# A change to a kernel

A Trainium2 kernel in Tile. Each change is traced through the code before it is run; then its result is given, and at the end why.

## The kernel

This version passes the check below. Parts that the changes do not touch are left out, as marked.

~~~python
from contextlib import ExitStack, nullcontext
import concourse.bass as bass
import concourse.tile as tile
from concourse import mybir
from concourse.masks import make_identity
from concourse._compat import with_exitstack
F32 = mybir.dt.float32
F32R = mybir.dt.float32r
BF16 = mybir.dt.bfloat16
AF = mybir.ActivationFunctionType
ALU = mybir.AluOpType
AX = mybir.AxisListType
PSUM = bass.MemoryType.PSUM
DRAM = bass.MemoryType.DRAM
S = 112
# ... lines 16 to 22 left out
SWEEPS = ["l0x", "l1s", "l1x", "l1f", "l2x", "l2f", "l3s", "l3x", "l3f"]
PAIRS = [("l0x", "l1s"), ("l1x", "l1f"), ("l2x",), ("l2f", "l3s"), ("l3x", "l3f")]
SPAN = dict(l0x=26, l1s=8, l1x=14, l1f=8, l2x=38, l2f=6, l3s=11, l3x=20, l3f=6)
GB = 2
class Slot:
    def __init__(self, a, r=None, b=None, c=None):
        self.st = [a, r, b, c, None]
class Unit:
    def __init__(self):
        self.atoms, self.slots = [], []
        self.needs = ()
class Weights(dict):
# ... lines 35 to 39 left out
    return passes * max(n, 2 * m) / 2.4
class Kern:
    BUFS = dict(w=8, x=11, xh=4, ki=6, s1=9, sm=32, ot=7, pp2=4, k3=11, h=3, qs=2, k6=5)
    PBUFS = dict(sc=3, ps1=4, acc=1)
    LAGS = dict(
        l0x=[0, 1, 3, 4, 7],
        l1s=[0, 1, 3, 4, 5],
        l1x=[0, 1, 3, 6, 7],
        l1f=[0, 1, 5, 0, 3],
        l2x=[0, 1, 2, 3, 3],
        l2f=[0, 0, 0, 0, 0],
        l3s=[0, 0, 1, 2, 2],
        l3x=[0, 1, 3, 4, 4],
        l3f=[0, 4, 1, 4, 3],
    )
    LEAD = dict(
        l0x=dict(load=11, stats=10, apply=6, cload=11, cstats=8, cut=8, ctrans=5, q=4, k=[2, -2], v=-1),
        l1s=dict(load=5, stats=5, apply=3, q=2, k=2, v=1),
        l1x=dict(load=17, stats=12, apply=10, cload=14, cut=14, q=8, apart=[2, -1], k=4, v=-1, v2=[-2, -4, -6, -7], again=-7),
# ... lines 59 to 65 stand in the diff
    EARLY = 4
    HORIZON = dict(l0x=8, l1s=8, l1x=11, l1f=11, l2x=16, l2f=1, l3s=19, l3x=14, l3f=9)
    PARTS = dict(l0x=3, l1s=3, l1x=3, l1f=6, l2x=3, l2f=3, l3s=2, l3x=1, l3f=4)
    SCTAG = dict(l1x=("ps1", "sc"), l3x=("sc", "sc"))
    TWICE = ()
    SHARE = {
        ("l0x", "copy"): (1, 0, 0), ("l0x", "xn"): (0, 1, 2), ("l0x", "ohi"): (0, 1, 0), ("l0x", "prob"): (0, 1, 7),
        ("l0x", "split"): (0, 1, 1),
        ("l1s", "clip"): (0, 1, 1), ("l1s", "vcopy"): (0, 1, 0), ("l1s", "round"): (0, 1, 1), ("l1s", "rest"): (0, 1, 3),
        ("l1s", "exp4"): (2, 1, 0), ("l1s", "xn"): (0, 1, 2),
        ("l1x", "rest"): (0, 1, 2), ("l1x", "round"): (0, 1, 1), ("l1x", "raw"): (2, 1, 0),
        ("l1x", "ctx"): (1, 1, 0),
        ("l1f", "rest"): (0, 1, 2), ("l1f", "lower"): (0, 1, 2), ("l1f", "raw"): (1, 2, 0), ("l1f", "split"): (0, 1, 2),
        ("l1f", "gate"): (1, 0, 0), ("l1f", "upper"): (0, 2, 1),
        ("l2x", "split"): (1, 1, 0), ("l2x", "vcopy"): (1, 2, 0), ("l2x", "ohi"): (1, 1, 0), ("l2x", "copy"): (2, 1, 0),
        ("l2x", "raw"): (1, 1, 0), ("l2x", "rest"): (0, 1, 1),
        ("l2f", "rest"): (0, 1, 1), ("l2f", "upper"): (0, 1, 1), ("l2f", "relu"): (1, 0, 0),
        ("l3s", "raw"): (2, 1, 0), ("l3s", "qhi"): (1, 2, 0), ("l3s", "prob4"): (0, 1, 2), ("l3s", "copy"): (1, 0, 0),
        ("l3s", "ohi"): (1, 1, 0), ("l3s", "rest"): (0, 1, 3), ("l3s", "vcopy"): (2, 1, 0),
        ("l3x", "raw"): (0, 1, 0), ("l3x", "rest"): (0, 1, 3), ("l3x", "split"): (1, 1, 1), ("l3x", "xn"): (0, 1, 1),
        ("l3x", "ohi"): (1, 1, 0),
        ("l3f", "split"): (1, 1, 0), ("l3f", "relu"): (1, 0, 0), ("l3f", "lower"): (0, 1, 3), ("l3f", "xn"): (0, 1, 1),
        ("l3f", "rest"): (0, 1, 0), ("l3f", "raw"): (3, 1, 0),
    }
    SHARES = dict(
        split=(0, 1, 0), rest=(0, 0, 1), copy=(1, 1, 0), vcopy=(1, 1, 0), norm=(0, 0, 1), prob=(0, 0, 1), prob4=(0, 0, 1), round=(2, 3, 0), gate=(1, 1, 0),
        upper=(1, 0, 0), lower=(0, 0, 1), xn=(0, 1, 0), zero=(0, 0, 1), ctx=(0, 1, 0), crest=(0, 0, 1), wide=(0, 1, 0), qhi=(1, 0, 0), qlo=(0, 0, 1),
        fk=(1, 0, 0), clip=(0, 1, 0),
        raw=(1, 0, 0), ohi=(1, 0, 0), khi=(1, 0, 0), whi=(1, 0, 0), relu=(0, 1, 0), exp4=(1, 0, 0), sq=(1, 0, 0),
    )
    def __init__(self, ctx, tc, A, out, B, sweeps):
        self.tc, self.nc, self.A, self.out, self.B = tc, tc.nc, A, out, B
        self.sweeps = sweeps
        self.uid = 0
        self.cp = ctx.enter_context(tc.tile_pool(name="cp", bufs=1))
        self.wp = ctx.enter_context(tc.tile_pool(name="wp", bufs=1))
        self.sp = ctx.enter_context(tc.tile_pool(name="sp", bufs=1))
        self.pp = ctx.enter_context(tc.tile_pool(name="pp", bufs=1, space=PSUM))
# ... lines 104 to 110 stand in the diff
        make_identity(nc, self.ident)
        self.identb = c("identb", [128, 128], BF16)
        make_identity(nc, self.identb)
        self.nhalf = c("nhalf", [128, 4], F32)
        nc.gpsimd.memset(self.nhalf, -0.5)
        self.magic = c("magic", [128, 1], F32)
        nc.gpsimd.memset(self.magic, MAGIC)
        self.evod = c("evod", [128, 2], F32)
        nc.gpsimd.memset(self.evod, 0.0)
        for e in range(2):
            nc.vector.tensor_reduce(
                self.evod[:, e : e + 1], self.ident.rearrange("p (a b d) -> p a b d", b=2, d=16)[:, :, e, :], AX.XY, ALU.add
            )
        self.biases = c("biases", [128, D], F32R)
        self.parity = c("parity", [128, 2], F32)
        self.pick = c("pick", [128, 8], F32R)
        pick = c("pick_", [128, 8], F32)
        nc.vector.tensor_reduce(pick, self.ident.rearrange("p (n b) -> p n b", b=2)[:, :8, :], AX.X, ALU.add)
# ... lines 129 to 140 left out
    def t(self, shape, dt, tag, bufs=None):
        self.uid += 1
        return self.sp.tile(shape, dt, tag=tag, name=f"{tag}_{self.uid}", bufs=bufs or self.BUFS[tag])
    def ps(self, shape, tag="ps1", dt=F32):
        self.uid += 1
        return self.pp.tile(shape, dt, tag=tag, name=f"{tag}_{self.uid}", bufs=self.PBUFS[tag])
    def dram(self, shape, dt, tag, bufs):
        self.uid += 1
        return self.dp.tile(shape, dt, tag=tag, name=f"{tag}_{self.uid}", bufs=bufs)
# ... lines 150 to 167 left out
    def scale(self, kind, out, in_, by, plus=None):
        e = self.turn(kind)
        if e == 0:
            kw = {} if plus is None else dict(bias=self.magic[: in_.shape[0]] if plus is MAGIC else plus)
            self.nc.scalar.activation(out, in_, AF.Identity, scale=by, **kw)
        elif plus is not None:
            (self.nc.vector if e == 1 else self.nc.gpsimd).tensor_scalar(out, in_, by, plus, ALU.mult, ALU.add)
        elif e == 1:
            self.nc.vector.tensor_scalar(out, in_, by, None, ALU.mult)
        else:
            self.nc.gpsimd.tensor_scalar(out, in_, by, 1.0, ALU.mult, ALU.mult)
# ... lines 179 to 185 left out
    def split(self, src, hi, lo, kinds=("split", "rest")):
        self.copy(kinds[0], hi, src)
        self.eng(kinds[1]).tensor_tensor(lo, src, hi.bitcast(F32), ALU.subtract)
# ... lines 189 to 193 left out
    PARITY = ["L3_xattn_" + p + n for p in "mc" for n in ("wq", "wk", "q_b", "k_b")]
    def vec(self, name, ncol):
        t = self.t([128, ncol], F32, "vec_" + name, 1)
        if name in self.PARITY:
            a = self.A[name].rearrange("(m j d) -> j d m", j=2, d=16)
            for j in range(2):
                self.early.append(lambda j=j: self.nc.sync.dma_start(t[:, j : j + 1], a[j].unsqueeze(2)))
            return t
        self.early.append(lambda: self.nc.sync.dma_start(t, self.A[name].rearrange("(c p) -> p c", p=128)))
        return t
    def vectors(self, n=None):
        while self.early and n != 0:
            if n is None or self.lastq is None:
                self.early.pop(0)()
                continue
            with self.tc.issue_after(self.lastq.ins):
                self.early.pop(0)()
            n -= 1
    BIAS = dict(
        l1s="L1_xattn_a1_bo", l1x="L1_xattn_a2_bo", l1f="L1_xattn_ff_b2", l2x="L2_xattn_bproj", l2f="L2_xattn_b2",
        l3s="L3_xattn_m_proj_b", l3x="L3_xattn_c_proj_b", l3f="L3_xattn_f_b2",
    )
    def load_biases(self):
        nc = self.nc
        self.zeros = self.dram([128, 8 * S], F32, "zeros", 1)
# ... lines 219 to 227 left out
        nc.vector.tensor_scalar(raw, hi.bitcast(F32), self.parity[:, 0:1], None, ALU.mult)
        nc.vector.scalar_tensor_tensor(self.biases, lo, self.parity[:, 1:2], raw, ALU.mult, ALU.add)
# ... lines 230 to 234 left out
    def scalar(self, name):
        t = self.t([128, 1], F32, "s_" + name, 1)
        self.early.append(lambda: self.nc.sync.dma_start(t, self.A[name].partition_broadcast(128)))
        return t
    FIRST = tuple("L0_xattn_" + n for n in ("wk", "wv", "wq"))
    def wtile(self, r, *parts):
# ... lines 241 to 243 left out
        for pi, (key, src, k0, kc, n0, n, *by) in enumerate(parts):
            by = by[0] if by else 1.0
            for q, m in [(q, m) for q in range(kc) for m in range(0, n, 256)]:
                def load(first=pi == 0 and q == 0 and m == 0, o=o, kc=kc, src=src, k=k0 + q, m=m, n0=n0, n=n):
                    if first:
                        self.uid += 1
                        box["w"] = self.wp.tile([128, 2048], F32R, tag="w", name=f"w_{self.uid}", bufs=self.BUFS["w"])
                    v = box["w"][:, o : o + kc * n * 2].rearrange("p (k h n) -> p k h n", k=kc, h=2)
                    a = self.A[src].rearrange("(k p) n -> p k n", p=128)
                    raw = self.t([128, 256], F32, "k3" if src in self.FIRST else "xh")
                    self.lastw = self.nc.sync.dma_start(raw, a[:, k, n0 + m : n0 + m + 256])
                    return v, raw
                def cut(v, raw, q=q, m=m, src=src, key=key, done=q == kc - 1 and m + 256 >= n, by=by):
                    if by != 1.0:
                        self.nc.vector.tensor_scalar(raw, raw, by, None, ALU.mult)
                    hi, lo = v[:, q, 0, m : m + 256], v[:, q, 1, m : m + 256]
                    if src in self.PARITY:
# ... lines 261 to 265 left out
                chunks.append((load, cut))
            o += kc * n * 2
        return chunks
    def rtile(self, r, key, src, kc, n0, n):
        def load():
            self.uid += 1
            v = self.wp.tile([128, kc, n], F32, tag="w", name=f"w_{self.uid}", bufs=self.BUFS["w"])
            self.nc.sync.dma_start(v, self.A[src].rearrange("(k p) n -> p k n", p=128)[:, :, n0 : n0 + n])
# ... lines 274 to 276 left out
        return [(load, cut)]
    def weights(self, s):
        p = "L%s_xattn_" % s[1]
# ... lines 280 to 282 left out
        if s == "l0x":
            at += [self.wtile(r, ("k", p + "wk", 0, 2, 0, 256), ("v", p + "wv", 0, 2, 0, 256))] + wide("q", "wq", 1024) + deep("o", "wo")
        elif s == "l2x":
# ... lines 286 to 289 left out
        elif s[2] in "sx":
            p += {"l1s": "a1_", "l1x": "a2_", "l3s": "m", "l3x": "c"}[s]
            part = lambda z, f=1.0: (z, p + "w" + z, 0, 2, 0, 256, f)
            q = part("q", 0.25 if s[1] == "3" else 1.0)
            if s == "l3x" and self.early_kv():
                at.append(self.wtile(r, q, part("o")))
            else:
                at += [self.wtile(r, q, part("k")), self.wtile(r, part("v"), part("o"))]
            if s == "l1x":
                at += [self.wtile(r, (("v2", i), "L2_xattn_wv", 0, 2, i * 512, 512)) for i in range(2) if self.early_v(2 * i)]
            if s == "l3s" and self.early_kv():
                at.append(self.wtile(r, ("k2", "L3_xattn_cwk", 0, 2, 0, 256), ("v2", "L3_xattn_cwv", 0, 2, 0, 256)))
        elif s == "l1f":
            at += [self.rtile(r, ("1", i), p + "ff_w1", 2, i * 1024, 1024) for i in (1, 0)]
            at.append(self.rtile(r, "2", p + "ff_w2", 8, 0, 256))
# ... lines 305 to 314 left out
    def load_x(self, s, b):
# ... lines 316 to 319 left out
        src = self.A["x"][b] if i == 0 else self.xd[i - 1, b]
        if i == 0 and b >= GB:
            with self.tc.issue_after(self.lastw.ins):
                self.nc.sync.dma_start(x, src)
            return x
        self.later(lambda: self.nc.sync.dma_start(x, src))
        return x
    def later(self, f):
        if self.wait is None:
            f()
        else:
            self.wait.append(f)
# ... lines 332 to 336 left out
    def store_x(self, s, b, x):
# ... lines 338 to 342 left out
        else:
            d = self.dram([S, D], F32, f"xd{b}", 2)
# ... lines 345 to 350 left out
    def square(self, out, x, p):
# ... lines 352 to 356 left out
        st = self.t([p, 6], F32, "sm")
# ... lines 358 to 360 left out
        nc.vector.scalar_tensor_tensor(out, mv[:, 0:1], mv[:, 0:1], mv[:, 1:2], ALU.mult, ALU.add)
# ... lines 362 to 374 left out
    def norm_apply(self, xs, mv, r, g, bias, rms, raw=False):
        nc, gb = self.nc, len(xs)
        W = gb * S
        pst = self.ps([128, 2, W])
        for i in range(gb):
# ... lines 380 to 382 left out
            else:
                self.eng("xn").tensor_scalar(xh, xs[i], mv[:, i, 0:1], r[:S, i : i + 1], ALU.subtract, ALU.mult)
            for k in range(2):
                nc.tensor.transpose(pst[:, k, i * S : (i + 1) * S], xh[:, k * 128 : (k + 1) * 128], self.ident[:S, :S])
        if raw:
            h = self.t([128, 2, W], F32, "h")
# ... lines 389 to 391 left out
        h = self.t([128, 2, 2, W], F32R, "h")
        for k in range(2):
            if bias is None:
                self.scale("raw", h[:, k, 0, :], pst[:, k, :], g[:, k : k + 1])
                nc.vector.scalar_tensor_tensor(
                    h[:, k, 1, :], pst[:, k, :], g[:, k : k + 1], h[:, k, 0, :].bitcast(F32), ALU.mult, ALU.subtract
                )
                continue
            raw = self.t([128, W], F32, "xh")
# ... lines 401 to 403 left out
    def norm_atoms(self, s, b0, gb, st, g, bias, rms=False, raw=False):
        L = self.LEAD[s]
        def load():
            st["x"] = [self.load_x(s, b0 + i) for i in range(gb)]
        def stats():
            st["mv"], st["r"] = self.norm_stats(st["x"], rms)
        def apply():
            st["h"] = self.norm_apply(st["x"], st["mv"], st["r"], g, bias, rms, raw)
        return [(L["load"], 0, load), (L["stats"], 0, stats), (L["apply"], gb * 200, apply)]
    def kept(self, b):
        return self.cd.get(b)
    def early_v(self, qd):
        return qd < self.EARLY and "l1x" in self.sweeps and "l2x" in self.sweeps
    def early_kv(self):
        return "l3s" in self.sweeps and "l3x" in self.sweeps
    def values_atoms(self, s, b, wd, st):
        L = self.LEAD[s]
        r = []
        for qd in [qd for qd in range(4) if self.early_v(qd)]:
            z = {}
            def part(a0, na, qd=qd, z=z):
                if a0 == 0:
                    z["v"] = self.t([TB, 3, 256], F32, "k3")
                w = wd["v2", qd // 2]
                self.v64(lambda k, i: w[:, k, i, (qd % 2) * 256 : (qd % 2) * 256 + 256], st["c"], z["v"], a0, na)
                if a0:
                    d = self.vd[b, qd] = self.dram([TB, 3, 256], F32, f"vd{b}_{qd}", 1)
                    self.later(lambda: self.nc.sync.dma_start(d, z["v"]))
            r.append((L["v2"][qd], mm_cost(256, TB, 12), lambda part=part: part(0, 2)))
            r.append((L["v2"][qd], mm_cost(256, TB, 6), lambda part=part: part(2, 1)))
        return r
    def kv_atoms(self, s, b, wd, kb):
        nc = self.nc
        L = self.LEAD[s]
        st = {}
        def load():
            st["c"] = o = self.t([128, 2, 2, TE], F32R, "k6")
            nc.sync.dma_start(o.bitcast(F32), self.kept(b).bitcast(F32))
        def keep_v(v):
            d = self.v3[b] = self.dram([2, TB, 768], F32, f"v3_{b}", 1)
# ... lines 444 to 446 left out
        return (
            [(L["c2"], 0, load)]
            + self.qk_atoms(L["k2"], lambda: wd["k2"], lambda: lambda k, q: st["c"][:, k, q, :], TE, False, False, kb, None, f"k3_{b}", lambda d: self.k3.update({b: d}))
            + self.v_atoms(L["v2"], lambda: wd["v2"], lambda k, q, a: st["c"][:, k, q, a * TB : (a + 1) * TB], blocks, None, None, keep_v)
        )
    def ctx_atoms(self, s, b, c):
        nc = self.nc
        L = self.LEAD[s]
        def load():
# ... lines 456 to 460 left out
        def cut():
            c["c"] = o = self.t([128, 2, 2, TE], F32R, "k6")
# ... lines 463 to 467 left out
            if s != self.sweeps[-1]:
                d = self.dram([128, 2, 2, TE], F32R, f"cd{b}", 1)
                nc.sync.dma_start(d.bitcast(F32), o.bitcast(F32))
                self.cd[b] = d
        return [(L["cload"], 0, load), (L["cut"], 0, cut)]
    def ctx_norm_atoms(self, s, b, g, c):
        nc = self.nc
        L = self.LEAD[s]
        def load():
            c["cf"] = cf = self.t([TB, 3, D], F32, "k3")
            nc.sync.dma_start(cf, self.A["ctx"][b].rearrange("(a p) d -> p a d", p=TB))
        def stats():
# ... lines 480 to 486 left out
        def apply():
# ... lines 488 to 490 left out
        def trans():
            cf = c["cf"]
            c["c"] = o = self.t([128, 2, 2, TE], F32R, "k6")
            nc.gpsimd.memset(o[:, :, :, T:TE].bitcast(F32), 0.0)
            for k in range(2):
# ... lines 496 to 499 left out
                nc.vector.scalar_tensor_tensor(
                    o[:, k, 1, :T], pst[:, :T], g[:, k : k + 1], o[:, k, 0, :T].bitcast(F32), ALU.mult, ALU.subtract
                )
        return [(L["cload"], 0, load), (L["cstats"], 0, stats), (L["cut"], 0, apply), (L["ctrans"], 600, trans)]
# ... lines 504 to 563 left out
    def q64(self, w, h, W):
        nc = self.nc
        pq = self.ps([128, 2, W])
# ... lines 567 to 569 left out
        hl = self.t([128, 2, 2, W], F32R, "h")
        self.scale("whi", hl[:, :, 0, :], pq, 0.125)
        nc.vector.scalar_tensor_tensor(hl[:, :, 1, :], pq, 0.125, hl[:, :, 0, :].bitcast(F32), ALU.mult, ALU.subtract)
        qs = self.t([128, 4, 2, W], F32R, "qs")
        for j in range(2):
            for o in range(2):
                self.lastq = nc.sync.dma_start(qs[64 * o : 64 * o + 64, j::2, :, :].bitcast(F32), hl[64 * j : 64 * j + 64].bitcast(F32))
# ... lines 577 to 597 left out
    def cross64(self, s, wd, gvec, bvec, gqa, gkv=None):
        nc, B, gb = self.nc, self.B, GB
        W = gb * S
        units = []
        wq = lambda qd: lambda k, i, c: wd["q", qd // 2][:, k, i, (qd % 2) * 256 + c * 128 : (qd % 2) * 256 + c * 128 + 128]
        if gqa:
            wk = lambda qd: lambda k, i, m: wd["k"][:, k, i, m * 128 : m * 128 + 128]
            wv = lambda qd: lambda k, i: wd["v"][:, k, i, :]
        else:
            wk = lambda qd: lambda k, i, m: wd["k", qd // 2][:, k, i, (qd % 2) * 256 + m * 128 : (qd % 2) * 256 + m * 128 + 128]
            wv = lambda qd: lambda k, i: wd["v", qd // 2][:, k, i, (qd % 2) * 256 : (qd % 2) * 256 + 256]
        for b0 in range(0, B, gb):
            g = {}
            cx = [{} for _ in range(gb)]
            for qd in range(4):
                for i in range(gb):
                    units.append(self.unit64(s, b0, i, qd, gb, W, g, cx[i], wd, wq(qd), wk(qd), wv(qd), gqa, gkv, gvec, bvec))
        return units
    def unit64(self, s, b0, i, qd, gb, W, g, cx, wd, wq, wk, wv, gqa, gkv, gvec, bvec):
        nc = self.nc
        L = self.LEAD[s]
        u = Unit()
        st = {}
        bs = slice(i * S, (i + 1) * S)
        first = qd == 0
        kv = st if not gqa else cx
        if first and i == 0:
            u.needs = [b0 + e for e in range(gb)]
            u.atoms += self.norm_atoms(s, b0, gb, g, gvec, bvec, gqa)
        if first:
            u.atoms += self.ctx_norm_atoms(s, b0 + i, gkv, cx) if gqa else self.ctx_atoms(s, b0 + i, cx)
        if i == 0:
            u.atoms.append((L["q"], mm_cost(W, 128, 12), lambda: g.update({("q", qd): self.q64(wq, g["h"], W)})))
# ... lines 631 to 637 left out
        if not gqa or first:
            for m in range(2):
                u.atoms.append((L["k"][m], mm_cost(TE, 128, 6), lambda m=m: kv.update({("k", m): self.k64(wk, cx["c"], m)})))
            if not gqa and self.early_v(qd):
                u.atoms.append((L["vload"], 0, vload))
            else:
                u.atoms.append((L["v"], mm_cost(256, TB, 12), lambda: vproj(0, 2)))
                u.atoms.append((L["v"], mm_cost(256, TB, 6), lambda: vproj(2, 1)))
        def mk(m):
            z = {}
            def a():
                qs = g["q", qd]
                scs = []
                for j in range(2):
                    sc = self.ps([S, 512], "sc")
                    scs.append(sc)
                    hd = 2 * m + j
                    kk = kv["k", qd // 2][:, qd % 2, :] if gqa else kv["k", m][:, j, :]
                    for q in range(2):
                        nc.tensor.matmul(sc[:, :TE], qs[:, hd, q, bs], kk, start=q == 0, stop=q == 1)
                z["p"], z["sm"] = self.softmax(scs, T)
            def b():
                if not gqa:
                    st["pt", m] = self.t([TB, 2, 3 * S], F32, "k3")
                elif m == 0:
                    pt = self.t([TB, 2, 2, 3 * S], F32, "k6")
                    st["pt"], st["pt", 0], st["pt", 1] = pt, pt[:, 0], pt[:, 1]
                self.transpose_p(z["p"], st["pt", m])
            def c():
# ... lines 667 to 670 left out
                for mm in range(1 if gqa else 2):
                    for a in range(3):
                        ta = slice(a * S, (a + 1) * S)
                        for j in range(2):
                            hd = qd if gqa else 2 * mm + j
                            o = av[64 * j : 64 * j + 64]
                            nc.tensor.matmul(
                                o if gqa else o[:, mm, :],
                                vq[:, a, hd * 64 : hd * 64 + 64],
# ... lines 680 to 692 left out
                    self.bias_mm(s, g["acc"])
            for c in range(2):
                ch = 2 * qd + c
                wo = wd["o", ch // 4]
                self.mm3(
                    g["acc"][:, i, :], lambda q: st["ot"][:, q, c, :], lambda q: wo[:, ch % 4, q, :],
                    ch == 0 and i == 0 and s not in self.BIAS, ch == 7 and i == gb - 1,
                )
            if qd == 3 and i == gb - 1:
                self.residual(s, b0, g)
        u.slots[-1].st[4] = proj
        return u
    def residual(self, s, b0, g):
        for e, x in enumerate(g["xr" if s in self.AGAIN else "x"]):
            self.nc.vector.tensor_tensor(x, g["acc"][:, e, :], x, ALU.add)
            self.store_x(s, b0 + e, x)
    def keys_out(self, hl, W, tag, bufs):
        d = self.dram([2, 2, 16, 8, W], F32R, tag, bufs)
# ... lines 711 to 716 stand in the diff
        src = d.rearrange("q j d m n -> (q j d) m n")
        for ti, t in enumerate(ts):
            for u in range(2):
                self.nc.sync.dma_start(t[64 * u : 64 * u + 64].bitcast(F32), src[:, ti * n : (ti + 1) * n, :].bitcast(F32))
        return lambda m: ts[m // n][:, m % n, :]
    def queries_out(self, hl, s):
        ds = self.dqs.setdefault(s, [])
        if len(ds) < 3:
            d = self.dram([GB, 2, 2, 2, 16, 8, S], F32R, f"dq_{s}_{len(ds)}", 1)
            for i in range(GB):
                self.nc.sync.dma_start(d[i].rearrange("z q j d m n -> (z q j d) (m n)").bitcast(F32), self.zeros)
        else:
            d = ds.pop(0)
        ds.append(d)
        for i in range(GB):
            for j in range(2):
                o = d[i, j, :, j].rearrange("q d m n -> (d m) q n")
                self.nc.sync.dma_start(o.bitcast(F32), hl[j][:, :, i * S : (i + 1) * S].bitcast(F32))
        return d
    def queries_in(self, d, i):
        t = self.t([128, 2, 8, S], F32R, "qs")
        for q in range(2):
            src = d[i, :, q].rearrange("z j d m n -> (j d) z (m n)").bitcast(F32)
            for u in range(2):
                o = 64 * q + 32 * u
                self.nc.sync.dma_start(t[o : o + 32].rearrange("p z m n -> p z (m n)").bitcast(F32), src)
        return lambda hd: t[:, hd % 2, hd // 2, :]
    def queries_apart(self, i, c, bs):
        t = self.t([128, 8, S], BF16, "pp2")
        self.nc.gpsimd.tensor_tensor(
            t,
            i[:, c, bs].unsqueeze(1).to_broadcast([128, 8, S]),
            self.own.unsqueeze(2).to_broadcast([128, 8, S]),
            ALU.mult,
# ... lines 751 to 759 left out
    def qk_atoms(self, lead, w, src, W, isq, quant, prm, put, tag=None, keep=None, apart=False):
        nc = self.nc
        z = {}
        def half(c):
            if quant and c == 0:
                both = isq and not apart
                z["i"] = self.t([128, 2, 2, W] if both else [128, 2, W], BF16, "ot" if isq else "ki")
            pq = self.ps([128, W])
            for k in range(2):
                self.mm3(pq, lambda i: w()[:, k, i, c * 128 : (c + 1) * 128], lambda i: src()(k, i), k == 0, k == 1)
            if quant:
                f = self.fkq(pq, prm, [128, W])
                if isq and not apart:
                    for e in range(2):
                        nc.vector.tensor_scalar(z["i"][:, c, e, :], f, -MAGIC, self.evod[:, e : e + 1], ALU.add, ALU.mult)
                else:
                    nc.vector.tensor_scalar(z["i"][:, c, :], f, -MAGIC, None, ALU.add)
            else:
                z["hl", c] = hl = self.t([128, 2, W], F32R, "k3")
                hi, lo = hl[:, 0, :], hl[:, 1, :]
                by = prm[:, c : c + 1]
                self.shift("qhi", hi, pq, by)
                nc.vector.scalar_tensor_tensor(lo, pq, by, hi.bitcast(F32), ALU.add, ALU.subtract)
        def fin():
            if not quant:
# ... lines 785 to 790 stand in the diff
                    keep(d)
                else:
                    put(self.keys_in(d, W))
            elif isq:
                i = z["i"]
                put(i if apart else lambda hd: i[32 * (hd % 8 // 2) : 32 * (hd % 8 // 2) + 32, hd // 8, hd % 2, :])
            else:
                i = z["i"]
                put(lambda hd: i[:, hd // 8, :])
        cost = mm_cost(W, 128, 6)
        return [(lead, cost, lambda: half(0)), (lead, cost, lambda: half(1)), (lead, 0, fin)]
    def v_atoms(self, lead, w, lhs, blocks, inv, put, keep=None):
        nc = self.nc
        z = {}
        nb = len(blocks)
        R = blocks[0][1]
        def part(a0, na):
            if a0 == 0:
                if inv is not None:
# ... lines 810 to 829 left out
        def fin():
            if keep:
                keep(z["v"])
            else:
                put(self.v_of(z["v"], blocks))
        cost = mm_cost(256, R, 6)
        r = [(lead, cost * min(2, nb), lambda: part(0, min(2, nb)))]
        if nb > 2:
            r.append((lead, cost, lambda: part(2, 1)))
        return r + [(lead, 0, fin)]
    def v_of(self, v, blocks):
        return lambda a, hd: v[(hd // 4) % 2][: blocks[a][1], a, 4 * (hd // 8) + hd % 4, :]
    def attn16(self, s, wd, gvec, bvec, quant, self_attn, qb=None, kb=None, vb=None, dl=None):
        B, gb = self.B, GB
        units = []
        for b0 in range(0, B, gb):
            g = {}
            for i in range(gb):
                units.append(self.unit16(s, b0, i, gb, g, wd, quant, self_attn, qb, kb, vb, dl, gvec, bvec))
        return units
    def unit16(self, s, b0, i, gb, g, wd, quant, self_attn, qb, kb, vb, dl, gvec, bvec):
        nc = self.nc
        W = gb * S
        bs = slice(i * S, (i + 1) * S)
        L = self.LEAD[s]
        u = Unit()
        st = {}
        both = int(quant and self_attn)
        apart = quant and not self_attn
        hs = lambda: g["h"]
        if self_attn:
            blocks = [(0, S)]
            lhs = lambda k, q, a: g["h"](k, q)[:, bs]
        else:
            blocks = [(0, 128), (128, 128), (256, T - 256)] if quant else [(a * TB, TB) for a in range(3)]
            lhs = lambda k, q, a: st["c"][:, k, q, blocks[a][0] : blocks[a][0] + blocks[a][1]]
            if quant or not self.early_kv():
                u.atoms += self.ctx_atoms(s, b0 + i, st)
        nb = len(blocks)
        if i == 0:
            u.needs = [b0 + e for e in range(gb)]
            u.atoms += self.norm_atoms(s, b0, gb, g, gvec, bvec)
        wk, wq, wv = (lambda key: lambda: wd[key])("k"), (lambda key: lambda: wd[key])("q"), (lambda key: lambda: wd[key])("v")
        if not self_attn and not quant and self.early_kv():
            b = b0 + i
            def kload():
                st["k"] = self.keys_in(self.k3[b], TE)
            def vload():
                v = [self.t([TB, 3, 8, 32], F32, "k3") for _ in range(2)]
                for q in range(2):
                    nc.sync.dma_start(v[q].rearrange("p a h d -> p (a h d)"), self.v3[b][q])
                st["v"] = self.v_of(v, blocks)
            u.atoms += [(L["kload"], 0, kload), (L["vload"], 0, vload)]
        elif not self_attn:
            cs = lambda: lambda k, q: st["c"][:, k, q, :]
            u.atoms += self.qk_atoms(L["k"], wk, cs, TE, False, quant, dl["ik"] if quant else kb, lambda f: st.update(k=f))
# ... lines 886 to 897 stand in the diff
            u.atoms += self.values_atoms(s, b0 + i, wd, st)
        if s == "l3s" and self.early_kv():
            u.atoms += self.kv_atoms(s, b0 + i, wd, self.kb)
        def av(heads, pt, first, octets, ahead=True):
            if first:
                st["av"] = self.ps([128, 2, S])
            o = st["av"]
            turn = list(enumerate(heads))
            if ahead and nb > 1:
                turn = turn[2:] + turn[:2]
            with self.tc.high_priority(offset=400) if ahead else nullcontext():
                for a in range(nb):
                    for n, hd in turn:
                        r = hd % 4
                        oc = hd // 8 if both else 0
                        odd = hd // 4 % 2
                        nc.tensor.matmul(
                            o[32 * r : 32 * r + 32, oc, :],
                            st["v"](a, hd),
# ... lines 917 to 921 left out
            if octets:
# ... lines 923 to 927 left out
                if quant:
                    self.scale("ohi", hi, o, dl["so"])
                    nc.vector.scalar_tensor_tensor(lo, o, dl["so"], hi.bitcast(F32), ALU.mult, ALU.subtract)
# ... lines 931 to 934 left out
        def pair(pr):
            z = {}
            qd, m = pr // 2, pr % 2
            def a():
                scs = []
                for j in range(2):
                    sc = self.ps([S, 512], self.SCTAG[s][j])
                    scs.append(sc)
                    if quant:
                        hd = 2 * pr + j
                        q, k = st["q", hd // 8][:, hd % 8, :], st["k"](hd)
# ... lines 946 to 948 left out
                z["p"], z["sm"] = self.softmax(scs, T, dl["sc"][:S] if quant else None)
                if quant:
                    z["sm"] = self.times(z["sm"], 2, dl["dw"])
            def r():
                if not quant:
# ... lines 954 to 960 left out
            def b():
                if quant:
# ... lines 963 to 969 left out
            def c():
                if m == 0 or qd % 2 == 0 and s in self.TWICE:
                    return
                for qq in (qd - 1, qd) if s in self.TWICE else (qd,):
                    heads, ocs = range(4 * qq, 4 * qq + 4), [qq // 2] if qq % 2 else []
                    if quant:
                        with self.tc.issue_after(self.mark[s].ins):
                            av(heads, lambda a, r: st["pt", qq][: blocks[a][1], 3 * r + a, :], qq % 2 == 0, ocs, False)
                    else:
                        av(heads, lambda a, r: st["pt", qq, r // 2][:, r % 2, a * S : (a + 1) * S], qq % 2 == 0, ocs)
            return Slot(a, r, b, c)
        def quad(qd):
            z = {}
            heads = [2 * qd, 2 * qd + 1, 8 + 2 * qd, 9 + 2 * qd] if quant else [8 * (qd // 2) + qd % 2 + 2 * i for i in range(4)]
            def a():
                sc = self.ps([S, 4, S], "sc")
                if not quant:
                    nc.tensor.matmul(sc, self.identb[:S, :S], self.mask.unsqueeze(1).to_broadcast([S, 4, S]), start=True, stop=False)
                for j, hd in enumerate(heads):
                    if quant:
# ... lines 990 to 996 stand in the diff
                    z["sm"] = self.times(z["sm"], 4, dl["dw"])
            def r():
                p, rs = z["p"], self.recip(z["sm"], 4)
                if not quant:
                    self.eng("prob4").tensor_tensor(p, p, rs.unsqueeze(2).to_broadcast([S, 4, S]), ALU.mult)
                    return
                z["pq"] = pq = self.t([S, 4, 128], BF16, "s1")
                nc.gpsimd.memset(pq[:, :, S:], 0.0)
                self.quant_p(p, rs, pq[:, :, :S])
            def b():
                if quant:
                    z["pt"] = pt = self.t([128, 4, S], BF16, "s1")
                    nc.sync.dma_start_transpose(pt, z["pq"].rearrange("p h t -> p (h t)"))
                    return
                pst = self.ps([128, 4, S])
                for j in range(4):
                    nc.tensor.transpose(pst[:S, j, :], z["p"][:, j, :], self.ident[:S, :S])
                z["pt"] = self.t([S, 4, S], F32, "pp2")
                self.copy("copy", z["pt"], pst[:S])
            def c():
                pt = z["pt"]
                if quant:
# ... lines 1019 to 1038 left out
        if s in self.AGAIN:
            u.atoms.append((L["again"], 0, lambda: st.update(xr=self.load_x(s, b0 + i))))
        return u
    def ff(self, s, wd, gvec, bvec, b1, glu):
        return [self.unitff(s, b0, GB, wd, gvec, bvec, b1, glu) for b0 in range(0, self.B, GB)]
    def unitff(self, s, b0, gb, wd, gvec, bvec, b1, glu):
        nc = self.nc
        W = gb * S
        L = self.LEAD[s]
# ... lines 1048 to 1050 left out
        u.atoms += self.norm_atoms(s, b0, gb, g, gvec, bvec, raw=glu)
        def up(ch):
            pf = self.ps([128, W])
# ... lines 1054 to 1062 left out
        def gate(c):
            if c == 0:
                g["g"] = self.t([128, 8, W], F32, "qs")
            pf = up(c + 8)
            self.shift("gate", g["g"][:, c, :], pf, b1[:, c + 8 : c + 9])
        if glu:
            for c in range(8):
                u.atoms.append((L["gate"] + 7 - c, mm_cost(W, 0, 8), lambda c=c: gate(c)))
            u.atoms.append((L["gelu"], 0, lambda: nc.scalar.activation(g["g"], g["g"], AF.Gelu)))
        def mk(c):
            z = {}
            def a():
# ... lines 1075 to 1078 left out
                uu = self.t([128, W], F32, "s1")
                if glu:
                    nc.vector.scalar_tensor_tensor(uu, pf, b1[:, c : c + 1], g["g"][:, c, :], ALU.add, ALU.mult)
# ... lines 1082 to 1084 left out
                ul = z["ul"] = self.t([128, 2, W], F32R, "ot")
# ... lines 1086 to 1098 left out
                    )
                if c == 7:
                    self.residual(s, b0, g)
            return Slot(a, None, b)
        u.slots = [mk(c) for c in range(8)]
        if s in self.AGAIN:
            u.atoms.append((L["again"], 0, lambda: g.update(xr=[self.load_x(s, b0 + i) for i in range(gb)])))
        return u
    def deltas(self, i):
        nc = self.nc
        d = {k: self.scalar(f"L1_xattn_d_{k}{i}") for k in "qkvw"}
        r = {"dw": d["w"]}
        one = lambda nm: self.t([128, 1], F32, nm + i, 1)
        for k in "qkv":
            r["i" + k] = one("i" + k)
        r["sc"] = one("sc")
        r["so"] = one("so")
        def f():
            for k in "qkv":
# ... lines 1118 to 1124 stand in the diff
        if s == "l0x":
            return self.cross64(s, wd, self.vec(n + "gq", 2), None, True, self.vec(n + "gkv", 2))
        if s == "l2x":
            return self.cross64(s, wd, self.vec(n + "ln1_w", 2), self.vec(n + "ln1_b", 2), False)
        if s in ("l1s", "l1x"):
            q = "1" if s == "l1s" else "2"
            return self.attn16(
                s, wd, self.vec(f"{n}ln{q}_g", 2), self.vec(f"{n}ln{q}_b", 2), True, q == "1", dl=self.deltas(q)
            )
        if s in ("l3s", "l3x"):
            q, p = ("1", "m") if s == "l3s" else ("2", "c")
# ... lines 1136 to 1142 stand in the diff
            )
        b = {"l1f": ("ln3_g", "ln3_b", "ff_b1"), "l2f": ("ln2_w", "ln2_b", "b1"), "l3f": ("ln3_g", "ln3_b", "f_b1")}[s]
        return self.ff(
            s, wd, self.vec(n + b[0], 2), self.vec(n + b[1], 2), self.vec(n + b[2], 16 if s == "l1f" else 8), s == "l1f"
        )
    def order(self, units):
        ev = []
        t0 = 0.0
        pairs = [[s for s in p if s in self.sweeps] for p in PAIRS]
        done, last = 0.0, 0
        for p in [p for p in pairs if p]:
            dur = sum(SPAN[s] for s in p)
            t0 = max(t0, done - self.OVER.get(p[0], 1e9))
            if len(p) == 1 or last == 1:
                ev += [(t0, -1, 0, k, None, Slot(lambda: None)) for k in range(self.PAUSE)]
            last = len(p)
            for q, s in enumerate(p):
                n = sum(len(u.slots) for u in units[s])
                off = max(GB * dur + self.DELAY[s] * dur, done + self.GAP - t0) if q else 0.0
                k = 0
                for ui, u in enumerate(units[s]):
                    for sl in u.slots:
                        ev.append((t0 + off + dur * self.B * k / n, self.sweeps.index(s), ui, k, s, sl))
                        k += 1
            t0 += dur * self.B
            done = t0 + off
        ev.sort(key=lambda e: e[:4])
        return [(e[4], e[2], e[5]) for e in ev]
# ... lines 1171 to 1177 stand in the diff
        units = {}
        for s in self.sweeps:
            units[s] = self.sweep_units(s, ws[s][1])
            if s == self.sweeps[0]:
                self.vectors()
        slots = self.order(units)
        begin, end = {}, {}
        for k, (s, ui, _) in enumerate(slots):
            if s is None:
                continue
            begin.setdefault((s, ui), k)
            end[s, ui] = k
        first = {s: begin[s, 0] for s in self.sweeps}
        mine = {s: [k for k, e in enumerate(slots) if e[0] == s] for s in self.sweeps}
        due = {}
        for s in self.sweeps:
            for n, k in enumerate(mine[s]):
                for q in range(1, 5):
                    m = n + self.LAGS[s][q]
                    j = mine[s][m] if m < len(mine[s]) else mine[s][-1] + m - len(mine[s]) + 1
                    due.setdefault(j, []).append((q, k))
        for j in due:
            due[j].sort()
        after = {s: max(j for j in due if any(slots[k][0] == s for _, k in due[j])) + 1 for s in self.sweeps}
        atoms = {}
        for s in self.sweeps:
            n, at = 0, []
            for u in units[s]:
                for q, (lead, cost, f) in enumerate(u.atoms):
                    m = n - lead
                    d = mine[s][m] if 0 <= m < len(mine[s]) else mine[s][0] + m if m < 0 else mine[s][-1] + m - len(mine[s]) + 1
                    at.append((d, m, len(at), cost, f, u.needs if cost == 0 and lead == self.LEAD[s]["load"] else ()))
                n += len(u.slots)
            atoms[s] = sorted(at, key=lambda e: e[:3])
        wq = {s: [(k == 0,) + c for tl in ws[s][0] for k, c in enumerate(tl)] for s in self.sweeps}
        free_at = {}
        for s in self.sweeps:
# ... lines 1215 to 1222 left out
            elif s == "l2x":
# ... lines 1224 to 1226 left out
            elif not (s == "l3x" and self.early_kv()):
# ... lines 1228 to 1235 left out
        def load_w(s):
# ... lines 1237 to 1240 left out
            held.append((ct, ld()))
# ... lines 1242 to 1250 left out
        def settle(k, s):
            at = atoms[s]
# ... lines 1253 to 1255 left out
        def ahead(k):
            r = []
            for s in self.sweeps:
                for d, _, _, cost, _, needs in atoms[s]:
                    if d > k + self.HORIZON[s] or cost == 0 and (d > k or needs):
                        break
                    r.append((d, cost, s))
            return sorted(r, key=lambda e: e[0])
        def fill(k, share):
            nonlocal budget
            budget += share
            while budget > 0:
                q = [e for e in ahead(k) if e[1]]
                if not q:
                    break
                s = q[0][2]
                budget -= q[0][1]
                settle(k, s)
                self.cur = s
# ... lines 1275 to 1284 stand in the diff
            for s in self.sweeps:
                settle(k, s)
            need, parts = 0.0, 3
            if k < len(slots):
                s, ui, sl = slots[k]
                while s and atoms[s] and atoms[s][0][0] <= k:
                    assert all(self.have_x(s, b) for b in atoms[s][0][5]), (s, ui)
                    self.cur = s
                    atoms[s].pop(0)[4]()
                cut_w()
                for z in self.sweeps:
                    if wq[z]:
                        if not wq[z][0][0] or free_w > 0:
                            load_w(z)
                        break
                acc, parts = 0.0, self.PARTS.get(s, 3)
                for d, c, _ in ahead(k):
                    acc += c
                    need = max(need, acc / max(1, d - k))
# ... lines 1304 to 1315 left out
        assert not any(atoms.values())
# ... lines 1317 to 1319 left out
def layout(inputs):
# ... lines 1321 to 1328 left out
    for k in ("wq", "wk", "wv", "wo"):
# ... lines 1330 to 1345 left out
    for k in "qkv":
        r[n + "w" + k] = I[n + "W" + k].reshape(1024, 256).T
# ... lines 1348 to 1362 left out
def kernel(**inputs):
# ... lines 1364 to 1370 left out
    for name, a in layout(inputs).items():
        arrays[f"in_{name}_dram"] = a
        A[name] = nc.dram_tensor(f"in_{name}_dram", a.shape, _mybir.dt.from_np(a.dtype), kind="ExternalInput").ap()
# ... lines 1374 to 1378 left out
~~~

## The check

Each version is built for the chip and then run in the instruction-level simulator with its race detector on. The run must end, and the outputs must be finite and agree with the reference within bounds. A version can fail by a data race, a semaphore race, a deadlock, NaN or inf, wrong values, a read of memory that it has not written, or a refusal by the build. The simulator fills memory that was never written with NaN and refuses most reads of bytes that still belong to an earlier tile. Tile gives a tile its slot at its first write; tiles of one tag take their slots in the order in which the code first writes them, while other ready work may be reordered; a deadlock over slots is found when the kernel is built.

## Change 1, to the kernel above

~~~diff
--- before.py
+++ after.py
@@ -59,7 +59,7 @@
         l1f=dict(load=13, stats=11, apply=10, gate=2, gelu=1, again=-3),
         l2x=dict(load=10, stats=7, apply=6, cload=11, cut=7, q=4, k=[1, 1], v=0, vload=2),
         l2f=dict(load=6, stats=5, apply=3),
-        l3s=dict(load=10, stats=8, apply=7, q=7, qload=3, k=6, v=3, c2=4, k2=1, v2=1),
+        l3s=dict(load=10, stats=8, apply=7, q=7, qload=3, k=6, v=3, c2=7, k2=1, v2=1),
         l3x=dict(load=16, stats=11, apply=10, cload=13, cut=12, q=9, qload=4, k=8, v=6, kload=8, vload=4),
         l3f=dict(load=3, stats=3, apply=2),
     )
@@ -104,7 +104,7 @@
         self.dp = ctx.enter_context(tc.tile_pool(name="dp", bufs=1, space=DRAM))
         nc = self.nc
         self.turns, self.cur, self.wait = {}, None, None
-        self.early, self.lastq = [], None
+        self.early, self.then, self.lastq = [], [], None
         self.dqs = {}
         c = lambda name, shape, dt: self.cp.tile(shape, dt, name=name, tag=name)
         self.ident = c("ident", [128, 128], F32)
@@ -711,6 +711,19 @@
         for j in range(2):
             self.nc.sync.dma_start(d[:, j].rearrange("q d m n -> (d m) q n").bitcast(F32), hl[j].bitcast(F32))
         return d
+    def keys_out_apart(self, hl, tag, bufs):
+        d = self.dram([GB, 2, 2, 16, 8, S], F32R, tag, bufs)
+        for i in range(GB):
+            for j in range(2):
+                o = d[i, :, j].rearrange("q d m n -> (d m) q n")
+                self.nc.sync.dma_start(o.bitcast(F32), hl[j][:, :, i * S : (i + 1) * S].bitcast(F32))
+        return d
+    def keys_in_apart(self, d, i):
+        t = self.t([128, 8, S], F32R, "k6")
+        src = d[i].rearrange("q j d m n -> (q j d) (m n)")
+        for u in range(2):
+            self.nc.sync.dma_start(t[64 * u : 64 * u + 64].rearrange("p m n -> p (m n)").bitcast(F32), src.bitcast(F32))
+        return lambda m: t[:, m, :]
     def keys_in(self, d, W):
         n = 4
         ts = [self.t([128, n, W], F32R, "k6") for _ in range(8 // n)]
@@ -785,6 +798,9 @@
                 hl = [z["hl", 0], z["hl", 1]]
                 if isq:
                     put(self.queries_out(hl, self.cur))
+                    return
+                if apart:
+                    put(self.keys_out_apart(hl, f"dk{W}", 3))
                     return
                 d = self.keys_out(hl, W, tag or f"dk{W}", 1 if tag else 3)
                 if keep:
@@ -886,12 +902,14 @@
         if i == 0:
             u.atoms += self.qk_atoms(L["q"], wq, hs, W, True, quant, dl["iq"] if quant else qb, lambda f: g.update(q=f), apart=apart)
             if self_attn:
-                u.atoms += self.qk_atoms(L["k"], wk, hs, W, False, quant, dl["ik"] if quant else kb, lambda f: g.update(k=f))
+                u.atoms += self.qk_atoms(L["k"], wk, hs, W, False, quant, dl["ik"] if quant else kb, lambda f: g.update(k=f), apart=not quant)
         if apart:
             for c in range(2):
                 u.atoms.append((L["apart"][c], 0, lambda c=c: st.update({("q", c): self.queries_apart(g["q"], c, bs)})))
         if not quant:
             u.atoms.append((L["qload"], 0, lambda: st.update(q=self.queries_in(g["q"], i))))
+            if self_attn:
+                u.atoms.append((L["qload"], 0, lambda: st.update(k=self.keys_in_apart(g["k"], i))))
         if self_attn or quant or not self.early_kv():
             u.atoms += self.v_atoms(L["v"], wv, lhs, blocks, dl["iv"] if quant else None, lambda f: st.update(v=f))
         if s == "l1x":
@@ -990,7 +1008,7 @@
                         r = slice(32 * (hd % 8 // 2), 32 * (hd % 8 // 2) + 32)
                         q, k = g["q"](hd)[:, bs], g["k"](hd)[r, bs]
                     else:
-                        q, k = st["q"](hd), g["k"](hd // 2)[:, bs]
+                        q, k = st["q"](hd), st["k"](hd // 2)
                     self.mark[s] = nc.tensor.matmul(sc[:, j, :], q, k, start=quant, stop=quant or j == 3)
                 z["p"], z["sm"] = self.softmax4(sc, dl["sc"][:S] if quant else None)
                 if quant:
@@ -1118,7 +1136,7 @@
                 nc.vector.reciprocal(r["i" + k], d[k])
             nc.vector.scalar_tensor_tensor(r["sc"], d["q"], 0.25, d["k"], ALU.mult, ALU.mult)
             nc.vector.tensor_tensor(r["so"], d["w"], d["v"], ALU.mult)
-        self.early.append(f)
+        self.then.append(f)
         return r
     def sweep_units(self, s, wd):
         n = f"L{s[1]}_xattn_"
@@ -1136,7 +1154,7 @@
             if s == "l3s" and self.early_kv():
                 self.kb = self.vec(n + "ck_b", 2)
             qb = self.vec(f"{n}{p}q_b", 2)
-            self.early.append(lambda: self.nc.vector.tensor_scalar(qb, qb, 0.25, None, ALU.mult))
+            self.then.append(lambda: self.nc.vector.tensor_scalar(qb, qb, 0.25, None, ALU.mult))
             return self.attn16(
                 s, wd, self.vec(f"{n}ln{q}_g", 2), self.vec(f"{n}ln{q}_b", 2), False, q == "1",
                 qb=qb, kb=None if s == "l3x" and self.early_kv() else self.vec(f"{n}{p}k_b", 2), vb=self.vec(f"{n}{p}v_b", 2),
@@ -1171,7 +1189,7 @@
     DELAY = dict(l1s=3, l1f=5, l3s=3, l3f=2)
     GAP = 30.0
     PAUSE = 4
-    OVER = dict(l2x=0.0, l3x=34.0)
+    OVER = dict(l2x=0.0, l3x=51.0)
     def run(self):
         self.xd, self.cd, self.vd, self.k3, self.v3, self.mark = {}, {}, {}, {}, {}, {}
         ws = {s: self.weights(s) for s in self.sweeps}
@@ -1275,10 +1293,13 @@
                 atoms[s].pop(0)[4]()
                 settle(k, s)
         for k in range(max(max(due), len(slots)) + 1):
-            if 8 <= k < 40:
+            if 8 <= k < 34:
                 self.vectors(2)
+            if k == 34:
+                self.vectors()
+                for f in self.then:
+                    f()
             if k == 40:
-                self.vectors()
                 cut_w()
                 self.load_biases()
             free_w += free_at.get(k, 0)
~~~

### Trace

**Step 1. The hunks in order.**
- `LEAD["l3s"]`: `c2` goes from 4 to 7, so the context tile (tag `k6`, 5 slots) is loaded three l3s slots earlier.
- `self.then = []` is a new list.
- `keys_out_apart` and `keys_in_apart` use DRAM tag `dk224` with 3 buffers and SBUF tag `k6`, tile [128,8,112].
- `fin`: `isq` now returns early, and `apart` chooses the new writer.
- l3s keys get `apart=not quant`, plus a `qload` atom per unit that writes `st["k"]`.
- `quad.a` reads `st["k"](hd // 2)`.
- `deltas.f` and the `qb` scaling move from `early` to `then`.
- `OVER["l3x"]` goes from 34 to 51.
- `run`: `vectors(2)` runs for k 8..33, and at k = 34 there is a flush followed by every `then`. `load_biases` stays at k = 40.

**Step 2. Key layout in DRAM.** W = 2·112 = 224. `hl[j]` is [128,2,224], and the slice for i is [128,2,112]. `d[i, :, j]` is [q2, d16, m8, n112], rearranged to (d m)=128, q=2, n=112, so the shapes match. For i=0 the columns are 0..111, for i=1 they are 112..223, and j covers both halves. Every element of the [2,2,2,16,8,112] tile is written before any read. The bytes equal the old [2,2,16,8,224] tile, so the tag size does not change.

**Step 3. Reading back.** `d[i]` as `(q j d) (m n)` is [64,896], and its strides merge cleanly. It goes to partitions 0..63 and 64..127 of a [128,8,112] tile, so both halves are written. The old partition was 64u+32q+16j+d, and it is the same now. The old operand was `g["k"](hd//2)[:, bs]`, [128,112]; the new one is `t[:, m, :]`, also [128,112] with the same data. The SBUF side steps partitions only in dim 0, which the Trainium skill's SBUF page requires. The values are therefore the same.

**Step 4. Who sets `st["k"]`, and when?** `g["k"]` is put by `fin` at lead 6. The new atom has lead 3: for i=0 it falls three slots after `fin`, and for i=1 later still. `quad.a` of the unit runs at lead 0. The DRAM write and read are both Tile accesses to one tile, so the semaphore comes from Tile. Could the quantised l1s meet the new reader? `if not quant:` encloses the atom and `g["k"](hd)[r, bs]` is kept for quant, so no.

**Step 5. The early return in `fin`.** Without `return`, queries would also take the key path. The hunk adds `return` after `queries_out`. The l3x keys and `kv_atoms` call with `apart` False and keep `keys_out`. l1x passes `apart=True`, but with `quant` true, so `if not quant` skips the new branch.

**Step 6. DRAM buffers.** A pair of l3s spans 8 slots. `dk224` lives from lead 6 to i=1's `qload` at +1, about 7 slots, so at most 2 of its tiles are live.

**Step 7. Is a `then` result read before k = 34?** The first user is l1s. Pair (l0x, l1s) has dur 34 and l0x has 8 slots per batch, one each 4.25. l1s starts at 5·34 = 170, which is l0x slot 40, so its first slot is k = 41 if at least six batches exist. Its load has lead 5, so d = 36, and `needs` stops `ahead` there; q has lead 2 (d = 39). All are above 34. B is not printed; with four batches l1s would begin at k = 32 and this would break, but offsets of five batches and a last mark of 40 point to a larger B.

**Step 8. Does each `then` read loaded data?** After l0x the list holds about 37 DMAs, two per k from k = 8, so it is empty near k = 27, and `self.vectors()` at 34 closes any remainder. The `f` of `deltas` reads `d[...]`, already written. `qb` is scaled once per sweep, before l3s and l3x use it. The first `vectors()` covers only l0x, which adds nothing to `then`.

**Step 9. `k6` slots inside l3s.** Per unit of 4 slots the context tile lives from -7 to -1 (at most 2) and the key tile from -3 to +3 (at most 2). That is 4 of 5.

**Step 10. `k6` across l3s and l3x.** Call l3s's end 0, in slots of 4.25. l3x now starts at -12 with 0.765 per slot. For l3s units named by start, first writes run: k(-16), then X0a, X0b and c(-12), at -19; k(-12), c(-8) at -15; X1a, X1b at -12; k(-8), c(-4) at -11; k(-4) at -7; X2 near -5.9. At -12, X1b is sixth and waits for X0a, last read by l3x slot 3 near -9.7, and that reader does not need X1b. Then k(-8), before its first read at -8, and c(-4) take the slots of k(-12) and c(-8), last read at -9. k(-4) waits for X0b, last read by l3x slot 7 at -6.65. Could k2 matmuls pulled ahead after -7 block that? They take `ps1` and `k3`, while the l3x scores take `sc` (`SCTAG`), and the probability tiles they need were traced earlier. No cycle is visible.

**Step 11. `qs`, two slots.** Order: q(-16), q(-12), xq0, q(-8), xq1, q(-4), xq2. xq1 waits for xq0, released at -6.65 and needed at -5.9. q(-4) waits for q(-8), released at -5 and needed at -4. The order resolves.

**Step 12. `x` tiles and the assert.** At -18, three l3s pairs and one l3x pair hold 8 of 11 `x` tiles; at -12 it is again 8. The assert for batches 2 and 3 falls at l3x slot 0, time -51. With eight batches, l3s finishes them near -64, so it holds. `settle` and the accumulator allocation of `unit16` are left out, so a clash over the single `acc` slot cannot be judged.

**Step 13. Weighing.** The layout, the names and the parameter order close. The riskiest new access is `st["k"](hd // 2)`, closed by the `qload` atom at lead 3 with `keys_in_apart`. The residual risk is a slot deadlock from the longer l3s/l3x overlap, for which the printed lines show no cycle. A pass is forecast.

Verdict before the run: it passes the check (chance of passing: 70 in 100).

### Result

The version passed the check. It also gave the right result on a Trainium2 chip.

## Why change 1 passed

A near version read memory that it had not written, or went out of bounds:

~~~text
RuntimeError: Attempt to read data for sbuf tensor iq1_9_114 (id: 26) accessed memory that's uninitialized
~~~

From that version to this one:

~~~diff
--- before.py
+++ after.py
@@ -1294,7 +1294,7 @@
                 settle(k, s)
         for k in range(max(max(due), len(slots)) + 1):
-            if 8 <= k < 44:
+            if 8 <= k < 34:
                 self.vectors(2)
-            if k == 48:
+            if k == 34:
                 self.vectors()
                 for f in self.then:
~~~

The change could most easily have broken in the move of `deltas.f` and the `qb` scaling out of `early` into `then`. The reciprocals that fill `iq1` are now written only when `run` reaches `for f in self.then:`. The rule, from the code and the message, is that a tile's writer must be traced before its reader. Tile orders only accesses that it has already seen.

The printed constants give the times. The l0x/l1s pair has dur 34. l1s is offset by 2·34 + 3·34 = 170, and at 4.25 per l0x slot its first slot is k = 41 if there are at least six batches (B is not printed). Its load atom is then due at 36 and its `q` atoms, lead 2, at 39. `ahead` breaks at the load's `needs`, so nothing behind it can be filled before the load is traced at 36. `if k == 34:` therefore writes `iq1` before any reader, and `self.vectors()` just before it flushes the remaining parameter loads.

The near version differs only in these bounds: `8 <= k < 44` and `if k == 48:`. There `half(0)` reaches `self.fkq(pq, prm, [128, W])` with `dl["iq"]` by k = 39, at least nine iterations before `f`. The message names exactly that tile, `iq1_9_114`, as uninitialized.

The trace in hindsight. The forecast was right. Steps 7 and 8 decided it: l1s's first due atom is at 36, above 34, and about 37 loads drained two per k from 8 are gone before 34. Two side remarks are false, and neither bears on the result. Steps 1 and 5 call the return after `queries_out` new, but the `return` that the diff shows as context already stood there; what is new is the `apart` branch. Step 7 says that with four batches l1s would begin at k = 32, but `order` would start l1x at 34·4 = 136, before l1s at 170, so k = 32 would be an l1x slot. Step 7 inferred the batch count from the offsets, since B is not printed; the pass fits at least six batches and goes against the four-batch case that it feared. Step 12 left the accumulator slot and `settle` open because those lines are left out; the build and the run show that no slot deadlock arises, and that the longer l3s/l3x overlap in steps 10 and 11 resolves.

To carry over. When parameter preparation is deferred to a fixed iteration of an emission loop, compute the earliest iteration at which any consumer can be emitted, leads and fill horizon included, and check that the preparation, and the loads that it reads, are traced before it.
